# A change to a kernel

A Trainium2 kernel in raw Bass. Each change is traced through the code before it is run; then its result is given, and at the end why.

## The inputs

From the reference program:

~~~python
kernel_name = 'mk_conv_seq_d2_conv_nchw256_7ca1c2'
~~~

The reference program's inputs, by name, type and shape:

~~~text
x: float32 [4, 256, 64, 64]
L0_conv_w1: float32 [16, 256]
L0_conv_b1: float32 [16]
L1_conv_weights: float32 [256, 256, 3, 3]
L1_conv_gamma: float32 [256]
L1_conv_beta: float32 [256]
~~~

## The kernel

This version passes the check below. Parts that the changes do not touch are left out, as marked.

~~~python
from contextlib import ExitStack
import numpy as np
import concourse.bass as bass
from concourse import mybir
F32 = mybir.dt.float32
F32R = mybir.dt.float32r
BF16 = mybir.dt.bfloat16
I16 = mybir.dt.int16
ALU = mybir.AluOpType
ACT = mybir.ActivationFunctionType
AX = mybir.AxisListType
ds = bass.ds
NB, C, H, W = 4, 256, 64, 64
N = H * W
CT = C // 128
KF = 16
KE = 3 * KF
KS = KE + 2
S0 = 64
MT = N // 128
QC = 512
QT = QC // 128
CH = N // QC
NT = NB * CH
GM = 2
G = MT // GM
NG = NT * G
GW = GM * QC
SU = 2 * G
LAG = 24
RP = 3
SL = N // 512
FW = 512
FU = N // (2 * FW)
XP = 6
XB = 3
XG = MT // 4
DEN = 10.0
EPS = 1e-5
TAPS = 9
PW = W + 2
UR = 16
UN = H // UR
UP = UR // 2
VK = 4
VLEN = VK * CT * UP * PW
PADLEN = CT * (UR + 2) * PW
def v_view(t):
    return t[:, 0:VLEN].rearrange("p (k c r w) -> p k c r w", k=VK, c=CT, w=PW)
def pad_view(t):
    return t[:, 0:PADLEN // 2].bitcast(BF16).rearrange("p (c r w) -> p c r w", c=CT, w=PW)
def load_x2(sp, x2d, b, to, sems):
    view = x2d.rearrange("(b t p n) -> b t p n", t=CT, p=128, n=N)
    per = UR * W
    for k in range(UN):
        for c in range(CT):
            sp.dma_start(to[:, c, k * per:(k + 1) * per], view[b, c, :, k * per:(k + 1) * per]
                         ).then_inc(sems[k], 16)
def sign_unit(nc, act, b, u, r, r_in, due, pads, signed, tiles=range(CT)):
    lo, hi = max(u * UR - 1, 0), min((u + 1) * UR + 1, H)
    for k in range(lo // UR, (hi - 1) // UR + 1):
        act.wait_ge(r_in[k], due)
    row = lo - (u * UR - 1)
    for c in tiles:
        nc.scalar.activation(pads[u % 2][:, c, row:row + hi - lo, 1:1 + W],
                             r[:, c, lo * W:hi * W].rearrange("p (h w) -> p h w", w=W),
                             ACT.Sign).then_inc(signed, 1)
def transform_unit(nc, pad, v, v_done):
    d = [pad[:, :, k:k + 2 * UP - 1:2, :] for k in range(4)]
    nc.gpsimd.tensor_tensor(v[:, 0], d[0], d[2], ALU.subtract)
    nc.gpsimd.tensor_tensor(v[:, 1], d[1], d[2], ALU.add)
    nc.gpsimd.tensor_tensor(v[:, 2], d[2], d[1], ALU.subtract)
    nc.gpsimd.tensor_tensor(v[:, 3], d[1], d[3], ALU.subtract).then_inc(v_done, 1)
def attention(nc, x, xt, w1r, cols, wn, wt, rd, x2d, T0, shared):
    xn, An, Bn, fw, tab, wk, al, sems = shared
    w_in, w_signed, wk_done, al_done, r0_in, pad_zero, signed, v_done, x2_stored = sems
    pads = [pad_view(fw), pad_view(tab)]
    V = [v_view(An), v_view(Bn)]
    sw = [xn[:, c, TAPS * C:TAPS * C * 3 // 2].bitcast(BF16).rearrange("p (t o) -> p t o", o=C) for c in range(CT)]
    with ExitStack() as ctx:
        def sb(name, shape, dt):
            return ctx.enter_context(nc.sbuf_tensor(name, shape, dt))
        def ps(name, shape, dt=F32):
            return ctx.enter_context(nc.psum_tensor(name, shape, dt))
        def sem(name):
            return ctx.enter_context(nc.semaphore(name))
        T = [T0, sb("T1", [128, N], F32R)]
        U = [sb(f"U{k}", [128, QC], F32R) for k in range(2)]
        xh = sb("xh", [128, MT, C], F32R)
        xl = sb("xl", [128, MT, C], F32R)
        P = sb("P", [128, 2, GW], F32)
        Ph = sb("Ph", [128, RP, GW], F32R)
        Pl = sb("Pl", [128, RP, GW], F32R)
        xres = sb("xres", [128, 2, CT, QC], F32)
        tc = sb("tc", [128, CT, QC], F32)
        R = sb("R", [128, QC], F32)
# ... lines 97 to 149 left out
        r_in = sem("r_in")
# ... lines 151 to 161 left out
        x2_done = sem("x2_done")
# ... lines 163 to 167 left out
        PA = G * (NT - 1)
        UH = LAG - 2
        def unit_count(v):
            return v + 1 - UH if v >= 2 * UH else v // 2 + 1
        def unit_at(v):
            t, w = divmod(v, SU)
            pair, half = divmod(w, 2)
            j, i = divmod(pair, QT)
            return t, 2 * j + half, i
        HEAD_F = {0: (0, 1, 2), 4: (3,)}
        HEAD_HL = {0: (0, 1), 2: (2,), 4: (3,)}
        steps = [divmod(n, G) for n in range(-LAG, NG)]
        xb = x.rearrange("(b t p n) -> b p t n", t=CT, p=128, n=N)
        def projected(t, g):
            b, q = divmod(t, CH)
            if t >= 0 and b < NB - 1 and 1 <= q <= FU and g == 5:
                return (b + 1) * FU + q - 1
            return None
        def part_groups(t):
            if t == NT - 1:
                return (1, 2, 3, 4, 5, 6)
            if t % CH == 0:
                return (2, 5, 8, 11, 12, 13)
            if t % CH == CH - 1:
                return (1, 2, 3, 6, 9, 12)
            return (1, 3, 5, 7, 12, 13)
        def split_at(t, g):
            b, q = divmod(t, CH)
            if t < 0 or q not in (0, CH - 1):
                return None
            n = g + (G if q == 0 else 0) - 3
            nxt = b if q == 0 else b + 1
            if n % 3 == 2 or not 0 <= n // 3 < XG or not 0 < nxt < NB:
                return None
            return 2 * (nxt * XG + n // 3) + n % 3
        block = ctx.enter_context(nc.Block())
        @block.sync
        def _(sp):
            def load_piece(s):
                if s >= XP:
                    sp.wait_ge(f_filled, 2 * ((s - XP) // 2 + 1))
                b, sl = divmod(s, SL)
                sp.dma_start(xp[s % XP], xb[b, :, :, sl * 512:(sl + 1) * 512]).then_inc(xp_in[s % XP], 16)
            def load_xt(m):
                if m >= XB:
                    sp.wait_ge(xl_done, 2 * (m - XB + 1))
                at = m * (4 * 128 * C)
                sp.dma_start(landed[m % XB].rearrange("p k c -> p (k c)"),
                             xt[at:at + 4 * 128 * C].rearrange("(p n) -> p n", p=128)).then_inc(xt_in[m % XB], 16)
            def load_res(t):
                b, q = divmod(t, CH)
                if t >= 2:
                    sp.wait_ge(x2_stored, 16 * (t - 1))
                sp.dma_start(xres[:, t % 2], xb[b, :, :, q * QC:(q + 1) * QC]).then_inc(xres_in[t % 2], 16)
            def f_rows(s):
                b, k = divmod(s, FU)
                if b >= 2:
                    sp.wait_ge(e_done, (b - 1) * CH * G)
                sp.wait_ge(hl_done, s + 1)
                for base, landed_in in ((S0, ts_in), (0, te_in)):
                    for j in range(2):
                        at = (2 * k + j) * 512
                        sp.dma_start(T[b % 2][base:base + KS, at:at + 512].bitcast(F32),
                                     hl[s % 2][j * S0:j * S0 + KS, :]).then_inc(landed_in[s % 2], 16)
            def scan_rows(t):
# ... lines 233 to 245 left out
                for to, at in ((0, 0), (1, 2), (2, 1)):
                    sp.dma_start(U[t % 2][S0 + to * KF:S0 + (to + 1) * KF, :].bitcast(F32),
                                 src[row + at * KF:row + (at + 1) * KF, s]).then_inc(us_in[t % 2], 16)
            def energy_rows(t):
                sp.wait_ge(us_in[t % 2], 48 * (t // 2 + 1))
                if t >= 2:
                    sp.wait_ge(e_done, G * (t - 1))
                sp.dma_start(U[t % 2][0:KE, :].bitcast(F32), U[t % 2][S0:S0 + KE, :].bitcast(F32)).then_inc(ue_in[t % 2], 16)
            def shift_rows(t):
                sp.wait_ge(row_done, t + 1)
                for j in range(4):
                    sp.dma_start(U[t % 2][KE:KS, :].bitcast(F32).rearrange("k (i c) -> k i c", i=QT)[
                        :, :, j * 32:(j + 1) * 32], rows_t[j * 32:j * 32 + 2 * QT, :]).then_inc(row_in, 16)
                if t >= 1:
                    sp.wait_ge(r_in, 16 * t)
                for j in range(4):
                    sp.dma_start(rd.rearrange("(i c) -> i c", i=QT)[:, j * 32:(j + 1) * 32],
                                 rows_t[j * 32 + 2 * QT:j * 32 + 3 * QT, :]).then_inc(rd_out, 16)
            def load_r(t):
                sp.wait_ge(rd_out, 64 * (t + 1))
                if t >= 1:
                    sp.wait_ge(top_done, CT * t)
                    sp.wait_ge(scaled, CT * t)
                sp.dma_start(R[:], rd.rearrange("(o n) -> o n", o=1).to_broadcast([128, QC])).then_inc(r_in, 16)
            def store_x2(t):
                b, q = divmod(t, CH)
                sp.wait_ge(x2_done, CT * (t + 1))
                sp.dma_start(x2d.rearrange("(b t p n) -> b p t n", t=CT, p=128, n=N)[b, :, :, q * QC:(q + 1) * QC],
                             xres[:, t % 2]).then_inc(x2_stored, 16)
            sp.dma_start(w1s, w1r.rearrange("(t p) k -> p t k", p=128)).then_inc(w1_in, 16)
            load_piece(0)
# ... lines 277 to 336 left out
            def project(s, bank):
                for k in range(2 * s, 2 * s + 2):
                    pe.wait_ge(xp_in[k % XP], 16 * (k // XP + 1))
                for c in range(CT):
                    for j in range(2):
                        mm = pe.matmul(bank[j * S0:(j + 1) * S0, 0:512], w1s[:, c, :], xp[(2 * s + j) % XP][:, c, :],
                                       start=c == 0, stop=c == CT - 1)
                        if c == CT - 1:
                            mm.then_inc(f_filled, 1)
            def energy(e, k):
                t, g = divmod(e, G)
                b = t // CH
                m = g * GM + k
                return pe.matmul(ee[:, k * QC:(k + 1) * QC], T[b % 2][0:KS, m * 128:(m + 1) * 128],
                                 U[t % 2][0:KS, :], start=True, stop=True)
            def scan(v):
                t, j, i = unit_at(v)
                if v // 2 >= UH + 1:
                    pe.wait_ge(bsum_done, unit_count(v - 2))
                elif v % 2 == 0:
                    pe.wait_ge(bsum_done, (UH - 1) // 3 * 3 + 1)
                pe.matmul(sc[v % 2], U[t % 2][S0:S0 + KE, i * 128:(i + 1) * 128],
                          T[t // CH % 2][S0:S0 + KE, j * 512:(j + 1) * 512], start=True, stop=True).then_inc(s_done, 1)
            def scan_wide(u):
                t, j, i = unit_at(2 * u)
                if u >= 3:
                    pe.wait_ge(bsum_done, u - 2)
                for k in range(2):
                    mm = pe.matmul(wide[u % 3][:, k * 512:(k + 1) * 512],
                                   U[t % 2][S0:S0 + KE, i * 128:(i + 1) * 128],
                                   T[t // CH % 2][S0:S0 + KE, (j + k) * 512:(j + k + 1) * 512], start=True, stop=True)
                mm.then_inc(s_done, 1)
            def attend(t, g, c, i, half):
                k, w, p = ((0, xh, Ph), (0, xl, Ph), (1, xh, Ph), (1, xl, Ph), (0, xh, Pl), (1, xh, Pl))[i]
                s = (t * G + g) % RP
                rows = slice(half * 64, (half + 1) * 64)
                to = (acc_t, acc_b)[half][c]
                return pe.matmul(to[:, :], w[rows, g * GM + k, c * 128:(c + 1) * 128], p[rows, s, k * QC:(k + 1) * QC],
                                 start=g == 0 and i == 0, stop=g == G - 1 and i == 5)
# ... lines 376 to 446 left out
        def _(act):
            def exps(e):
                act.wait_ge(e_done, e + 1)
                if e >= 2:
                    act.wait_ge(pl_done, e - 1)
                mm = nc.scalar.activation(P[:, e % 2, :], ee[:], ACT.Exp)
                if e < PA:
                    mm.then_inc(p_done, 1)
                else:
                    act.wait_ge(av_done, 2 * (e - RP + 1))
                    nc.scalar.activation(Ph[:, e % RP, :], ee[:], ACT.Exp).then_inc(p_done, 1)
            def block_sum(v, to):
                t, j, i = unit_at(v)
                w = j * QT + i
                act.wait_ge(nmax_done, unit_count(v))
                nc.scalar.activation(to, to, ACT.Exp, bias=nb[:, t % 2, w:w + 1],
                                     accum_out=bsum[:, t % 2, w:w + 1]).then_inc(bsum_done, 1)
            def copy_bottom(t, c):
                if c == 0:
                    act.wait_ge(acc_done, 2 * (t + 1))
                else:
                    act.wait_ge(av_done, 2 * G * (t + 1))
                if t > 0:
                    act.wait_ge(x2_done, CT * (t - 1) + c + 1)
                nc.scalar.copy(tb[:, c, :], acc_b[c][:]).then_inc(bot_done, 1)
            def copy_f(s, bank):
                act.wait_ge(f_filled, 2 * (s + 1))
                if s >= 2:
                    act.wait_ge(hl_done, s - 1)
                nc.scalar.activation(Fp[s % 2][0:S0 + KS, :], bank[0:S0 + KS, 0:512], ACT.Identity,
                                     bias=col[0:S0 + KS, 0:1]).then_inc(fp_done, 1)
            act.wait_ge(fill_done, 1)
            nc.scalar.activation(dd[:, 0:1], sr[:, 31:32], ACT.Exp)
            act.wait_ge(col_in, 16)
            for t, g in steps:
                n = t * G + g
# ... lines 483 to 497 left out
                if g == 8 and 0 <= t + 1 < NT:
                    act.wait_ge(dd_done, t + 2)
                    nc.scalar.activation(wg[:], dd[:], ACT.Exp).then_inc(wg_done, 1)
                if projected(t, g) is not None:
                    copy_f(projected(t, g), ee)
                h = split_at(t, g)
                if h is not None:
                    m, p = divmod(h, 2)
                    b, k = divmod(h, 2 * XG)
                    act.wait_ge(xt_in[m % XB], 16 * (m // XB + 1))
                    act.wait_ge(av_done, 2 * ((b * CH - 1) * G + k + 1))
                    nc.scalar.copy(xh[:, 2 * k:2 * k + 2, :], landed[m % XB][:, 2 * p:2 * p + 2, :]).then_inc(xh_done, 1)
                if t == NT - 2 and g in (8, 10):
                    c = g // 2 - 4
                    act.wait_ge(w_in, 16 * CT)
                    nc.scalar.activation(sw[c].rearrange("p t o -> p (t o)"), xn[:, c, 0:TAPS * C],
                                         ACT.Sign).then_inc(w_signed, 1)
                if t == NT - 1 and 7 <= g < 11:
                    k, c = divmod(g - 7, CT)
                    act.wait_ge(pad_zero, 2)
                    sign_unit(nc, act, 0, k, xn, r0_in, 32, pads, signed, (c,))
        @block.vector
        def _(dve):
            def split_f(s):
                dve.wait_ge(fp_done, s + 1)
                rows = slice(0, S0 + KS)
                nc.vector.tensor_copy(f1[s % 2][rows, :].bitcast(F32R), Fp[s % 2][rows, :]).then_inc(f1_done, 1)
                dve.wait_ge(f1_done, s + 1)
                if s >= 2:
# ... lines 527 to 531 left out
                nc.vector.scalar_tensor_tensor(hl[s % 2][rows, :].bitcast(F32R), f1[s % 2][rows, :], col[rows, 1:2],
                                               Fp[s % 2][rows, :], ALU.mult, ALU.add).then_inc(hl_done, 1)
            def block_max(v, of):
                t, j, i = unit_at(v)
                w = j * QT + i
                dve.wait_ge(s_done, unit_count(v))
                nc.vector.tensor_reduce(nb[:, t % 2, w:w + 1], of, AX.X, ALU.max,
                                        negate=True).then_inc(nmax_done, 1)
            def lower(e):
                if e < PA:
                    dve.wait_ge(ph_done, e + 1)
                else:
                    dve.wait_ge(p_done, e + 1)
                if e >= RP:
                    dve.wait_ge(av_done, 2 * (e - RP + 1))
                nc.vector.tensor_tensor(Pl[:, e % RP, :], P[:, e % 2, :], Ph[:, e % RP, :].bitcast(F32),
                                        ALU.subtract).then_inc(pl_done, 1)
            def scale_top(t, c):
                dve.wait_ge(r_in, 16 * (t + 1))
                if c == 0:
                    dve.wait_ge(acc_done, 2 * (t + 1))
                else:
                    dve.wait_ge(av_done, 2 * G * (t + 1))
                if t > 0:
                    dve.wait_ge(joined, CT * (t - 1) + c + 1)
                nc.vector.tensor_tensor(tc[:, c, :], acc_t[c][:], R[:], ALU.mult).then_inc(top_done, 1)
            def finish(c):
                t = NT - 1
                d = CT * t + c
                scale_top(t, c)
                dve.wait_ge(x2_done, d)
                nc.vector.tensor_tensor(tb[:, c, :], acc_b[c][:, :], R[:], ALU.mult).then_inc(scaled, 1)
                dve.wait_ge(scaled, d + 1)
                dve.wait_ge(top_done, d + 1)
                nc.vector.tensor_tensor(tb[:, c, :], tb[:, c, :], tc[:, c, :], ALU.add).then_inc(joined, 1)
                dve.wait_ge(joined, d + 1)
                dve.wait_ge(xres_in[t % 2], 16 * (t // 2 + 1))
                nc.vector.tensor_tensor(xres[:, t % 2, c, :], tb[:, c, :], xres[:, t % 2, c, :],
                                        ALU.add).then_inc(x2_done, 1)
            def row_max(t):
                dve.wait_ge(nmax_done, unit_count(SU * (t + 1) - 1))
# ... lines 573 to 578 left out
                nc.vector.tensor_tensor(dd[:].rearrange("p (j i) -> p j i", i=QT),
                                        negm[:].rearrange("p (o i) -> p o i", o=1).to_broadcast([128, SL, QT]),
                                        nb[:, t % 2, :].rearrange("p (j i) -> p j i", i=QT),
                                        ALU.subtract).then_inc(dd_done, 1)
            def row_weights(t):
                dve.wait_ge(wg_done, t + 1)
# ... lines 585 to 592 left out
            def row_sum(t):
                dve.wait_ge(wd_done, t + 1)
                nc.vector.tensor_reduce(den[:], wd[:].rearrange("p (j i) -> p i j", i=QT), AX.X,
                                        ALU.add).then_inc(den_done, 1)
                dve.wait_ge(den_done, t + 1)
                nc.vector.reciprocal(sr[:, 2 * QT:3 * QT], den[:]).then_inc(stat_done, 1)
                dve.wait_ge(stat_done, t + 1)
                if t > 0:
                    dve.wait_ge(row_in, 64 * t)
                    dve.wait_ge(rd_out, 64 * t)
                nc.vector.transpose(rows_t[:], sr[:]).then_inc(row_done, 1)
            def make_weights(c, part):
                rows = [sw[c][:, 3 * k:3 * k + 3, :] for k in range(3)]
                if part == 0:
                    dve.wait_ge(w_signed, c + 1)
                    dve.wait_ge(xl_done, 2 * NB * XG)
                    nc.vector.tensor_copy(wk[:, c, 0, :, :], rows[0])
                    nc.vector.tensor_copy(wk[:, c, 3, :, :], rows[2])
                    nc.vector.tensor_tensor(wk[:, c, 1, :, :], rows[0], rows[2], ALU.add).then_inc(outer_done, 1)
                if part == 1:
                    dve.wait_ge(outer_done, c + 1)
                    nc.vector.tensor_tensor(wk[:, c, 2, :, :], wk[:, c, 1, :, :], rows[1],
                                            ALU.subtract).then_inc(inner_done, 1)
                if part == 2:
                    dve.wait_ge(inner_done, c + 1)
# ... lines 618 to 657 left out
        @block.gpsimd
        def _(pool):
            nc.gpsimd.memset(sr[:], 0.0).then_inc(fill_done, 1)
            nc.gpsimd.memset(nb[:], 1e30).then_inc(fill_done, 1)
            nc.gpsimd.memset(bsum[:], 0.0).then_inc(fill_done, 1)
            def lower_x(h):
                m, p = divmod(h, 2)
                k = h % (2 * XG)
                tiles = slice(2 * k, 2 * k + 2)
                if m < XG:
                    pool.wait_ge(xt_in[m % XB], 16 * (m // XB + 1))
                    nc.gpsimd.tensor_copy(xh[:, tiles, :], landed[m % XB][:, 2 * p:2 * p + 2, :]).then_inc(xh_done, 1)
                pool.wait_ge(xh_done, h + 1)
                nc.gpsimd.tensor_tensor(xl[:, tiles, :], landed[m % XB][:, 2 * p:2 * p + 2, :],
                                        xh[:, tiles, :].bitcast(F32), ALU.subtract).then_inc(xl_done, 1)
            def round_p(e):
                pool.wait_ge(p_done, e + 1)
                if e >= RP:
                    pool.wait_ge(av_done, 2 * (e - RP + 1))
                nc.gpsimd.tensor_copy(Ph[:, e % RP, :], P[:, e % 2, :]).then_inc(ph_done, 1)
            def scale_bottom(t, c):
                pool.wait_ge(r_in, 16 * (t + 1))
                pool.wait_ge(bot_done, CT * t + c + 1)
                nc.gpsimd.tensor_tensor(tb[:, c, :], tb[:, c, :], R[:], ALU.mult).then_inc(scaled, 1)
            def join(t, c):
                pool.wait_ge(scaled, CT * t + c + 1)
                pool.wait_ge(top_done, CT * t + c + 1)
                nc.gpsimd.tensor_tensor(tb[:, c, :], tb[:, c, :], tc[:, c, :], ALU.add).then_inc(joined, 1)
            def add_x(t, c):
                pool.wait_ge(joined, CT * t + c + 1)
                pool.wait_ge(xres_in[t % 2], 16 * (t // 2 + 1))
                nc.gpsimd.tensor_tensor(xres[:, t % 2, c, :], tb[:, c, :], xres[:, t % 2, c, :],
                                        ALU.add).then_inc(x2_done, 1)
            for h in range(2 * XG):
                lower_x(h)
            for t, g in steps:
                n = t * G + g
                e = n + 2
                if 0 <= e < PA:
                    round_p(e)
                part = None
                if t >= 1 and g in part_groups(t):
                    part = part_groups(t).index(g)
                if part in (0, 1):
                    scale_bottom(t - 1, part)
                if part in (2, 4):
                    join(t - 1, part // 4)
                if part in (3, 5):
                    add_x(t - 1, part // 5)
                h = split_at(*divmod(n - 1, G))
                if h is not None:
                    lower_x(h)
                if t == NT - 2 and g == 4:
                    pool.wait_ge(f_filled, 2 * NB * FU)
                    for k in range(2):
                        nc.gpsimd.memset((fw, tab)[k][:], 0.0).then_inc(pad_zero, 1)
                if t == NT - 1 and g in (9, 12):
                    k = g // 3 - 3
                    pool.wait_ge(signed, CT * (k + 1))
                    transform_unit(nc, pads[k], V[k], v_done)
def convolution(nc, gb, x2d, out, shared):
    SLOT = (0, 1, 2, 0)
    LAST = (1, 2, 3, 0)
    PIECE = UR * W
    xn, An, Bn, fw, tab, wk, al, sems = shared
    w_in, w_signed, wk_done, al_done, r0_in, pad_zero, signed, v_done, x2_stored = sems
    pads = [pad_view(fw), pad_view(tab)]
    V = [v_view(An), v_view(Bn)]
    wk_flat = wk[:, :, :, :, :].rearrange("p c k x o -> p (c k x o)")
    homes = [fw[:, 0:PIECE], tab[:, 0:PIECE]] + [
        t[:, m * 2 * PIECE:(m + 1) * 2 * PIECE].bitcast(F32) for t in (An, Bn, wk_flat) for m in range(2)]
    with ExitStack() as ctx:
        def sb(name, shape, dt):
            return ctx.enter_context(nc.sbuf_tensor(name, shape, dt))
        def sem(name):
            return ctx.enter_context(nc.semaphore(name))
        xr = [xn, sb("xr1", [128, CT, N], F32), sb("xr2", [128, CT, N], F32)]
        Y = sb("Y", [128, CT, NB * N], I16)
        m1 = sb("m1", [128, CT, UP * W], I16)
        plus = sb("plus", [128, UP * W], I16)
        minus = sb("minus", [128, UP * W], I16)
        none = sb("none", [128, CT, 1, PW], BF16)
        g2 = sb("g2", [128, 4], F32)
        st = sb("st", [128, CT, NB * UN * 2, 6], F32)
        mv = sb("mv", [128, CT, 2], F32)
        sm = sb("sm", [128, 12, CT], F32)
        eps = sb("eps", [128, 1], F32)
        pm = [[ctx.enter_context(nc.psum_tensor(f"pm{o}_{k}", [128, UP * W], F32)) for k in range(VK)]
              for o in range(CT)]
        g_in = sem("g_in")
        r_in = [r0_in] + [[sem(f"r_in{slot}_{k}") for k in range(UN)] for slot in (1, 2)]
        m_filled = sem("conv_filled")
        m1_done = sem("m1_done")
        half_done = sem("half_done")
        y_done = sem("y_done")
        edge_done = sem("edge_done")
        none_done = sem("none_done")
        stats_done = sem("stats_done")
        step = sem("step")
        aggregated = sem("aggregated")
        root_in = sem("root_in")
        root_done = sem("root_done")
        coef_done = sem("coef_done")
        home_in = sem("home_in")
        shift_added = sem("shift_added")
        r_done = sem("r_done")
        stored = sem("stored")
        block = ctx.enter_context(nc.Block())
        SM = (lambda k: sm[:, k, :])
        def pieces():
            for b in LAST:
                for c in range(CT):
                    for k in range(UN):
                        yield b, c, k, (xr[SLOT[b]][:, c, k * PIECE:(k + 1) * PIECE] if b else homes[c * UN + k])
        ORDER = (1, 2, 0, 3)
        @block.sync
        def _(sp):
            sp.dma_start(g2[:], gb).then_inc(g_in, 16)
            load_x2(sp, x2d, 1, xr[1], r_in[1])
            load_x2(sp, x2d, 2, xr[2], r_in[2])
            sp.wait_ge(signed, CT * UN)
            sp.wait_ge(x2_stored, 16 * NT)
            load_x2(sp, x2d, 3, xr[0], r_in[0])
            view = x2d.rearrange("(b t p n) -> b t p n", t=CT, p=128, n=N)
            for h, home in enumerate(homes):
                c, k = divmod(h, UN)
                if h == 0:
                    sp.wait_ge(v_done, NB * UN)
                if h == 2:
                    sp.wait_ge(m_filled, (NB * UN - 1) * CT * VK)
                if h == 4:
                    sp.wait_ge(m_filled, NB * UN * CT * VK)
                sp.dma_start(home, view[0, c, :, k * PIECE:(k + 1) * PIECE]).then_inc(home_in, 16)
            for n, (b, c, k, r) in enumerate(pieces()):
                sp.wait_ge(r_done, n + 1)
                sp.dma_start(out[b, c * 128:(c + 1) * 128, k * PIECE:(k + 1) * PIECE], r).then_inc(stored, 16)
            n = NB * CT * UN
            sp.wait_ge(stored, 16 * n)
        @block.gpsimd
        def _(pool):
            nc.gpsimd.memset(none[:], 0.0).then_inc(none_done, 1)
            pool.wait_ge(none_done, 1)
            def unit(U, u, edges):
                pool.wait_ge(m_filled, (U - 1) * (VK * CT))
                if u == 0:
                    nc.gpsimd.tensor_tensor(pads[0][:, :, 0:1, :], none[:], none[:], ALU.add).then_inc(edge_done, 1)
                    pool.wait_ge(edge_done, edges)
                if u == UN - 1:
                    nc.gpsimd.tensor_tensor(pads[1][:, :, UR + 1:UR + 2, :], none[:], none[:],
                                            ALU.add).then_inc(edge_done, 1)
                    pool.wait_ge(edge_done, edges)
                pool.wait_ge(signed, U * CT + CT)
                transform_unit(nc, pads[u % 2], V[u % 2], v_done)
            unit(2, 2, 0)
            unit(3, 3, 1)
            with pool.Fori(1, NB) as b:
                for u in range(UN):
                    unit(b * UN + u, u, b * 2 + (0 if u == 0 else 1))
        @block.scalar
        def _(act):
            for U in range(NB * UN):
                if U + 2 < NB * UN:
                    b, u = divmod(U + 2, UN)
                    act.wait_ge(v_done, U + 1)
                    sign_unit(nc, act, b, u, xr[SLOT[b]], r_in[SLOT[b]], 64 if b == 3 else 32, pads, signed)
                for o in range(CT):
                    n = U * CT + o
                    act.wait_ge(m_filled, VK * n + 1)
                    nc.scalar.copy(m1[:, o, :], pm[o][1][:]).then_inc(m1_done, 1)
            act.wait_ge(root_in, 1)
            nc.scalar.activation(SM(3), SM(2), ACT.Sqrt, bias=eps[:]).then_inc(root_done, 1)
            act.wait_ge(coef_done, 2)
            for b, c, k, r in pieces():
                if b:
                    act.wait_ge(r_in[SLOT[b]][k], 64 if b == 3 else 32)
                else:
                    act.wait_ge(home_in, 16 * len(homes))
                nc.scalar.activation(r, r, ACT.Identity, bias=sm[:, 9, c:c + 1]).then_inc(shift_added, 1)
        @block.tensor
        def _(pe):
            pe.wait_ge(wk_done, 1)
            with pe.Fori(0, NB * UN // 2) as h:
                for u in range(2):
                    pe.wait_ge(v_done, h * 2 + (u + 1))
                    for o in range(CT):
                        pe.wait_ge(y_done, h * (2 * CT) + (u * CT + o + 1))
                        for k in ORDER:
                            for c in range(CT):
                                for dx in range(3):
                                    mm = pe.matmul(pm[o][k][:], wk[:, c, k, dx, o * 128:(o + 1) * 128],
                                                   V[u][:, k, c, :, dx:dx + W],
                                                   start=c == 0 and dx == 0, stop=c == CT - 1 and dx == 2)
                            mm.then_inc(m_filled, 1)
        @block.vector
        def _(dve):
            nc.vector.memset(eps[:], EPS).then_inc(y_done, 2)
            dve.wait_ge(al_done, CT)
            dve.wait_ge(g_in, 16)
            count = [0]
            def then(ins):
                count[0] += 1
                ins.then_inc(step, 1)
                dve.wait_ge(step, count[0])
            then(nc.vector.tensor_scalar(SM(0), al[:], 1.0 / (C * TAPS), None, ALU.mult))
            then(nc.vector.tensor_tensor(SM(1), SM(0), SM(0), ALU.mult))
            then(nc.vector.tensor_tensor(SM(5), SM(0), g2[:, 0:2], ALU.mult))
            with dve.Fori(0, NB * UN // 2) as h:
                for u in range(2):
                    for o in range(CT):
                        n = u * CT + o
                        y = Y[:, o, ds(h * (2 * PIECE) + u * PIECE, PIECE)]
                        rows = y.rearrange("p (r two w) -> p r two w", two=2, w=W)
                        dve.wait_ge(m1_done, h * (2 * CT) + (n + 1))
                        dve.wait_ge(m_filled, h * (2 * CT * VK) + (n * VK + 2))
                        nc.vector.tensor_tensor(plus[:], pm[o][2][:], m1[:, o, :], ALU.add).then_inc(half_done, 1)
                        nc.vector.tensor_tensor(minus[:], m1[:, o, :], pm[o][2][:],
                                                ALU.subtract).then_inc(half_done, 1)
                        dve.wait_ge(half_done, h * (4 * CT) + (2 * n + 2))
                        dve.wait_ge(m_filled, h * (2 * CT * VK) + (n * VK + 3))
                        nc.vector.scalar_tensor_tensor(
                            rows[:, :, 0, :], plus[:].rearrange("p (r w) -> p r w", w=W), 0.5,
                            pm[o][0][:].rearrange("p (r w) -> p r w", w=W), ALU.mult, ALU.add)
                        dve.wait_ge(m_filled, h * (2 * CT * VK) + (n * VK + 4))
                        nc.vector.scalar_tensor_tensor(
                            rows[:, :, 1, :], minus[:].rearrange("p (r w) -> p r w", w=W), 0.5,
                            pm[o][3][:].rearrange("p (r w) -> p r w", w=W), ALU.mult, ALU.subtract
                        ).then_inc(y_done, 1)
                        dve.wait_ge(y_done, h * (2 * CT) + (n + 3))
                        for k in range(2):
                            nc.vector.bn_stats(st[:, o, ds(h * 4 + (u * 2 + k), 1), :].rearrange("p a s -> p (a s)"),
                                               Y[:, o, ds(h * (2 * PIECE) + (u * PIECE + k * 512), 512)]
                                               ).then_inc(stats_done, 1)
            dve.wait_ge(stats_done, NB * UN * CT * 2)
            for c in range(CT):
                nc.vector.bn_aggr(mv[:, c, :], st[:, c, :, :].rearrange("p a s -> p (a s)")).then_inc(aggregated, 1)
            dve.wait_ge(aggregated, CT)
            nc.vector.tensor_tensor(SM(2), SM(1), mv[:, :, 1], ALU.mult).then_inc(root_in, 1)
            dve.wait_ge(root_done, 1)
            then(nc.vector.reciprocal(SM(4), SM(3)))
            then(nc.vector.tensor_tensor(SM(7), SM(5), SM(4), ALU.mult))
            then(nc.vector.tensor_tensor(SM(8), SM(7), mv[:, :, 0], ALU.mult))
            nc.vector.tensor_tensor(SM(9), g2[:, 2:4], SM(8), ALU.subtract).then_inc(coef_done, 2)
            for n, (b, c, k, r) in enumerate(pieces()):
                dve.wait_ge(shift_added, n + 1)
                nc.vector.scalar_tensor_tensor(r, Y[:, c, b * N + k * PIECE:b * N + (k + 1) * PIECE],
                                               sm[:, 7, c:c + 1], r, ALU.mult, ALU.add).then_inc(r_done, 1)
def build(nc, x, xt, w1r, cols, wn, wt, gb, rd, x2d, out):
    with ExitStack() as ctx:
        def sb(name, shape, dt):
            return ctx.enter_context(nc.sbuf_tensor(name, shape, dt))
        def sem(name):
            return ctx.enter_context(nc.semaphore(name))
        with nc.sbuf_tensor("T0", [128, N], F32R) as T0:
            pass
        xn = sb("xn", [128, CT, N], F32)
        An = sb("An", [128, VLEN], BF16)
        Bn = sb("Bn", [128, VLEN], BF16)
        fw = sb("fw", [128, PADLEN // 2], F32)
        tab = sb("tab", [128, PADLEN // 2], F32)
        wk = sb("wk", [128, CT, VK, 3, C], BF16)
        al = sb("al", [128, CT], F32)
        sems = (sem("w_in"), sem("w_signed"), sem("wk_done"), sem("al_done"),
                [sem(f"r_in0_{k}") for k in range(UN)], sem("pad_zero"), sem("signed"), sem("v_done"),
                sem("x2_stored"))
        shared = (xn, An, Bn, fw, tab, wk, al, sems)
        attention(nc, x, xt, w1r, cols, wn, wt, rd, x2d, T0, shared)
        convolution(nc, gb, x2d, out, shared)
def kernel(x, L0_conv_w1, L0_conv_b1, L1_conv_weights, L1_conv_gamma, L1_conv_beta):
# ... lines 926 to 948 left out
    args = [nc.dram_tensor(n, a.shape, F32, kind="ExternalInput").ap() for n, a in arrays.items()]
    args.append(nc.dram_tensor("rd", (QC,), F32, kind="Internal").ap())
    args.append(nc.dram_tensor("x2", (NB * C * N,), F32, kind="Internal").ap())
    args.append(nc.dram_tensor("out", (NB, C, N), F32, kind="ExternalOutput").ap())
# ... lines 953 to 955 left out
~~~

## The check

Each version is built for the chip and then run in the instruction-level simulator with its race detector on. The run must end, and the outputs must be finite and agree with the reference within bounds. A version can fail by a data race, a semaphore race, a deadlock, NaN or inf, wrong values, a read of memory that it has not written, or a refusal by the build. The simulator fills memory that was never written with NaN and refuses most reads of bytes that still belong to an earlier tile. The race detector takes semaphore waits and drains, with what follows from them, as order. Queue order serves between TensorE's matmuls and transposes, except in the row-tile case below; on another engine it does not order a compute instruction's write after an earlier compute instruction's read, whatever the distance. It also counts as data races, when nothing orders them, two engines on one PSUM bank and 32-partition quadrant, reads included; two matmuls from different row tiles of one tiling mode into one bank and quadrant; and two Pool instructions in which different Q7 cores both read or both write the same 16 partitions, the cores being counted from each operand's start partition. A wait on an engine's compute instruction covers its earlier compute instructions. Most reads of SBUF or PSUM bytes last written under another tensor's name are refused, padding included.

## Change 1, to the kernel above

~~~diff
--- before.py
+++ after.py
@@ -45,6 +45,7 @@
 VK = 4
 VLEN = VK * CT * UP * PW
 PADLEN = CT * (UR + 2) * PW
+YX = VLEN - 3 * UR * W
 def v_view(t):
     return t[:, 0:VLEN].rearrange("p (k c r w) -> p k c r w", k=VK, c=CT, w=PW)
 def pad_view(t):
@@ -717,28 +718,30 @@
                     transform_unit(nc, pads[k], V[k], v_done)
 def convolution(nc, gb, x2d, out, shared):
     SLOT = (0, 1, 2, 0)
-    LAST = (1, 2, 3, 0)
     PIECE = UR * W
+    NU = NB * UN
     xn, An, Bn, fw, tab, wk, al, sems = shared
     w_in, w_signed, wk_done, al_done, r0_in, pad_zero, signed, v_done, x2_stored = sems
     pads = [pad_view(fw), pad_view(tab)]
-    V = [v_view(An), v_view(Bn)]
     wk_flat = wk[:, :, :, :, :].rearrange("p c k x o -> p (c k x o)")
-    homes = [fw[:, 0:PIECE], tab[:, 0:PIECE]] + [
-        t[:, m * 2 * PIECE:(m + 1) * 2 * PIECE].bitcast(F32) for t in (An, Bn, wk_flat) for m in range(2)]
+    spare = [fw[:, 0:PIECE], tab[:, 0:PIECE]]
+    homes = [t[:, m * 2 * PIECE:(m + 1) * 2 * PIECE].bitcast(F32) for t in (Bn, An, wk_flat) for m in range(2)] + spare
     with ExitStack() as ctx:
         def sb(name, shape, dt):
             return ctx.enter_context(nc.sbuf_tensor(name, shape, dt))
         def sem(name):
             return ctx.enter_context(nc.semaphore(name))
         xr = [xn, sb("xr1", [128, CT, N], F32), sb("xr2", [128, CT, N], F32)]
-        Y = sb("Y", [128, CT, NB * N], I16)
+        Yv = sb("Yv", [128, CT * NB * N + YX], I16)
+        Y = [Yv[:, o * NB * N:(o + 1) * NB * N] for o in range(CT)]
+        late = CT * NB * N - 3 * PIECE
+        V = [v_view(An), v_view(Bn), v_view(Yv[:, late:late + VLEN].bitcast(BF16))]
         m1 = sb("m1", [128, CT, UP * W], I16)
         plus = sb("plus", [128, UP * W], I16)
         minus = sb("minus", [128, UP * W], I16)
         none = sb("none", [128, CT, 1, PW], BF16)
         g2 = sb("g2", [128, 4], F32)
-        st = sb("st", [128, CT, NB * UN * 2, 6], F32)
+        st = sb("st", [128, CT, NU * 2, 6], F32)
         mv = sb("mv", [128, CT, 2], F32)
         sm = sb("sm", [128, 12, CT], F32)
         eps = sb("eps", [128, 1], F32)
@@ -753,23 +756,33 @@
         edge_done = sem("edge_done")
         none_done = sem("none_done")
         stats_done = sem("stats_done")
+        eps_done = sem("eps_done")
         step = sem("step")
         aggregated = sem("aggregated")
         root_in = sem("root_in")
         root_done = sem("root_done")
         coef_done = sem("coef_done")
-        home_in = sem("home_in")
+        home_in = [sem(f"home_in{h}") for h in range(2 * UN)]
         shift_added = sem("shift_added")
-        r_done = sem("r_done")
+        r_dve = sem("r_dve")
+        r_pool = sem("r_pool")
         stored = sem("stored")
         block = ctx.enter_context(nc.Block())
-        SM = (lambda k: sm[:, k, :])
-        def pieces():
-            for b in LAST:
-                for c in range(CT):
-                    for k in range(UN):
-                        yield b, c, k, (xr[SLOT[b]][:, c, k * PIECE:(k + 1) * PIECE] if b else homes[c * UN + k])
+        SM = (lambda k, c: sm[:, k, c:c + 1])
+        places = [(U, o) for U in range(NU - 3) for o in range(CT)]
+        places += [(NU - 3, 0), (NU - 2, 0), (NU - 1, 0), (NU - 2, 1), (NU - 3, 1), (NU - 1, 1)]
+        NP = len(places)
+        LAST0 = NP - 4
         ORDER = (1, 2, 0, 3)
+        pieces = []
+        for c in range(CT):
+            for b in (1, 2, 3):
+                for k in range(UN):
+                    pieces.append((b, c, k, xr[SLOT[b]][:, c, k * PIECE:(k + 1) * PIECE]))
+        for h in range(2 * UN):
+            pieces.append((0, h // UN, h % UN, homes[h]))
+        EARLY = 7
+        POOLED = (0, 2, 3, 5, 6)
         @block.sync
         def _(sp):
             sp.dma_start(g2[:], gb).then_inc(g_in, 16)
@@ -779,128 +792,171 @@
             sp.wait_ge(x2_stored, 16 * NT)
             load_x2(sp, x2d, 3, xr[0], r_in[0])
             view = x2d.rearrange("(b t p n) -> b t p n", t=CT, p=128, n=N)
-            for h, home in enumerate(homes):
+            def load_home(h):
                 c, k = divmod(h, UN)
-                if h == 0:
-                    sp.wait_ge(v_done, NB * UN)
-                if h == 2:
-                    sp.wait_ge(m_filled, (NB * UN - 1) * CT * VK)
-                if h == 4:
-                    sp.wait_ge(m_filled, NB * UN * CT * VK)
-                sp.dma_start(home, view[0, c, :, k * PIECE:(k + 1) * PIECE]).then_inc(home_in, 16)
-            for n, (b, c, k, r) in enumerate(pieces()):
-                sp.wait_ge(r_done, n + 1)
+                sp.dma_start(homes[h], view[0, c, :, k * PIECE:(k + 1) * PIECE]).then_inc(home_in[h], 16)
+            for n, (b, c, k, r) in enumerate(pieces):
+                if n == 4:
+                    sp.wait_ge(m_filled, (NP - 1) * VK)
+                    load_home(0)
+                    load_home(1)
+                if n == 7:
+                    sp.wait_ge(m_filled, NP * VK)
+                    sp.wait_ge(r_pool, len(POOLED))
+                    for h in range(2, 2 * UN):
+                        load_home(h)
+                if n in POOLED:
+                    sp.wait_ge(r_pool, POOLED.index(n) + 1)
+                else:
+                    sp.wait_ge(r_dve, n + 1 - sum(m < n for m in POOLED))
                 sp.dma_start(out[b, c * 128:(c + 1) * 128, k * PIECE:(k + 1) * PIECE], r).then_inc(stored, 16)
-            n = NB * CT * UN
-            sp.wait_ge(stored, 16 * n)
+            sp.wait_ge(stored, 16 * len(pieces))
         @block.gpsimd
         def _(pool):
             nc.gpsimd.memset(none[:], 0.0).then_inc(none_done, 1)
             pool.wait_ge(none_done, 1)
-            def unit(U, u, edges):
-                pool.wait_ge(m_filled, (U - 1) * (VK * CT))
+            edges = 0
+            for U in range(2, NU):
+                u = U % UN
+                if U >= 3:
+                    pool.wait_ge(m_filled, (U - 2) * (VK * CT))
                 if u == 0:
                     nc.gpsimd.tensor_tensor(pads[0][:, :, 0:1, :], none[:], none[:], ALU.add).then_inc(edge_done, 1)
+                    edges += 1
                     pool.wait_ge(edge_done, edges)
                 if u == UN - 1:
                     nc.gpsimd.tensor_tensor(pads[1][:, :, UR + 1:UR + 2, :], none[:], none[:],
                                             ALU.add).then_inc(edge_done, 1)
+                    edges += 1
                     pool.wait_ge(edge_done, edges)
                 pool.wait_ge(signed, U * CT + CT)
-                transform_unit(nc, pads[u % 2], V[u % 2], v_done)
-            unit(2, 2, 0)
-            unit(3, 3, 1)
-            with pool.Fori(1, NB) as b:
-                for u in range(UN):
-                    unit(b * UN + u, u, b * 2 + (0 if u == 0 else 1))
+                transform_unit(nc, pads[u % 2], V[U % 3], v_done)
+            for j, n in enumerate(POOLED):
+                b, c, k, r = pieces[n]
+                pool.wait_ge(shift_added, n + 1)
+                pool.wait_ge(r_in[SLOT[b]][k], 64 if b == 3 else 32)
+                nc.gpsimd.tensor_tensor(r, spare[j % 2], r, ALU.add).then_inc(r_pool, 1)
         @block.scalar
         def _(act):
-            for U in range(NB * UN):
-                if U + 2 < NB * UN:
-                    b, u = divmod(U + 2, UN)
-                    act.wait_ge(v_done, U + 1)
-                    sign_unit(nc, act, b, u, xr[SLOT[b]], r_in[SLOT[b]], 64 if b == 3 else 32, pads, signed)
-                for o in range(CT):
-                    n = U * CT + o
-                    act.wait_ge(m_filled, VK * n + 1)
-                    nc.scalar.copy(m1[:, o, :], pm[o][1][:]).then_inc(m1_done, 1)
-            act.wait_ge(root_in, 1)
-            nc.scalar.activation(SM(3), SM(2), ACT.Sqrt, bias=eps[:]).then_inc(root_done, 1)
-            act.wait_ge(coef_done, 2)
-            for b, c, k, r in pieces():
+            def copy_m(i):
+                act.wait_ge(m_filled, VK * i + 1)
+                if i >= 2:
+                    act.wait_ge(half_done, 2 * (i - 1))
+                nc.scalar.copy(m1[:, i % 2, :], pm[i % 2][1][:]).then_inc(m1_done, 1)
+            def root(c):
+                act.wait_ge(root_in, c + 1)
+                nc.scalar.activation(SM(3, c), SM(2, c), ACT.Sqrt, bias=eps[:]).then_inc(root_done, 1)
+            def add_shift(n):
+                b, c, k, r = pieces[n]
+                act.wait_ge(coef_done, c + 1)
+                if n in POOLED:
+                    j = POOLED.index(n)
+                    act.wait_ge(v_done, NU)
+                    if j >= 2:
+                        act.wait_ge(r_pool, j - 1)
+                    nc.scalar.activation(spare[j % 2], Y[c][:, b * N + k * PIECE:b * N + (k + 1) * PIECE], ACT.Identity,
+                                         bias=SM(9, c), scale=SM(7, c)).then_inc(shift_added, 1)
+                    return
                 if b:
                     act.wait_ge(r_in[SLOT[b]][k], 64 if b == 3 else 32)
                 else:
-                    act.wait_ge(home_in, 16 * len(homes))
-                nc.scalar.activation(r, r, ACT.Identity, bias=sm[:, 9, c:c + 1]).then_inc(shift_added, 1)
+                    act.wait_ge(home_in[c * UN + k], 16)
+                nc.scalar.activation(r, r, ACT.Identity, bias=SM(9, c)).then_inc(shift_added, 1)
+            for i, (U, o) in enumerate(places):
+                S = i // CT + 2
+                if i % CT == 0 and S < NU:
+                    b, u = divmod(S, UN)
+                    act.wait_ge(v_done, S - 1)
+                    sign_unit(nc, act, b, u, xr[SLOT[b]], r_in[SLOT[b]], 64 if b == 3 else 32, pads, signed)
+                copy_m(i)
+                if i == LAST0 + 1:
+                    root(0)
+                    for n in range(3):
+                        add_shift(n)
+                if i == LAST0 + 2:
+                    for n in range(3, 6):
+                        add_shift(n)
+                if i == LAST0 + 3:
+                    for n in range(6, 9):
+                        add_shift(n)
+            root(1)
+            for n in range(9, len(pieces)):
+                add_shift(n)
         @block.tensor
         def _(pe):
             pe.wait_ge(wk_done, 1)
-            with pe.Fori(0, NB * UN // 2) as h:
-                for u in range(2):
-                    pe.wait_ge(v_done, h * 2 + (u + 1))
-                    for o in range(CT):
-                        pe.wait_ge(y_done, h * (2 * CT) + (u * CT + o + 1))
-                        for k in ORDER:
-                            for c in range(CT):
-                                for dx in range(3):
-                                    mm = pe.matmul(pm[o][k][:], wk[:, c, k, dx, o * 128:(o + 1) * 128],
-                                                   V[u][:, k, c, :, dx:dx + W],
-                                                   start=c == 0 and dx == 0, stop=c == CT - 1 and dx == 2)
-                            mm.then_inc(m_filled, 1)
+            for i, (U, o) in enumerate(places):
+                pe.wait_ge(v_done, U + 1)
+                if i >= 2:
+                    pe.wait_ge(y_done, i - 1)
+                for k in ORDER:
+                    for c in range(CT):
+                        for dx in range(3):
+                            mm = pe.matmul(pm[i % 2][k][:], wk[:, c, k, dx, o * 128:(o + 1) * 128],
+                                           V[U % 3][:, k, c, :, dx:dx + W],
+                                           start=c == 0 and dx == 0, stop=c == CT - 1 and dx == 2)
+                    mm.then_inc(m_filled, 1)
         @block.vector
         def _(dve):
-            nc.vector.memset(eps[:], EPS).then_inc(y_done, 2)
+            nc.vector.memset(eps[:], EPS).then_inc(eps_done, 1)
             dve.wait_ge(al_done, CT)
             dve.wait_ge(g_in, 16)
+            dve.wait_ge(eps_done, 1)
             count = [0]
             def then(ins):
                 count[0] += 1
                 ins.then_inc(step, 1)
                 dve.wait_ge(step, count[0])
-            then(nc.vector.tensor_scalar(SM(0), al[:], 1.0 / (C * TAPS), None, ALU.mult))
-            then(nc.vector.tensor_tensor(SM(1), SM(0), SM(0), ALU.mult))
-            then(nc.vector.tensor_tensor(SM(5), SM(0), g2[:, 0:2], ALU.mult))
-            with dve.Fori(0, NB * UN // 2) as h:
-                for u in range(2):
-                    for o in range(CT):
-                        n = u * CT + o
-                        y = Y[:, o, ds(h * (2 * PIECE) + u * PIECE, PIECE)]
-                        rows = y.rearrange("p (r two w) -> p r two w", two=2, w=W)
-                        dve.wait_ge(m1_done, h * (2 * CT) + (n + 1))
-                        dve.wait_ge(m_filled, h * (2 * CT * VK) + (n * VK + 2))
-                        nc.vector.tensor_tensor(plus[:], pm[o][2][:], m1[:, o, :], ALU.add).then_inc(half_done, 1)
-                        nc.vector.tensor_tensor(minus[:], m1[:, o, :], pm[o][2][:],
-                                                ALU.subtract).then_inc(half_done, 1)
-                        dve.wait_ge(half_done, h * (4 * CT) + (2 * n + 2))
-                        dve.wait_ge(m_filled, h * (2 * CT * VK) + (n * VK + 3))
-                        nc.vector.scalar_tensor_tensor(
-                            rows[:, :, 0, :], plus[:].rearrange("p (r w) -> p r w", w=W), 0.5,
-                            pm[o][0][:].rearrange("p (r w) -> p r w", w=W), ALU.mult, ALU.add)
-                        dve.wait_ge(m_filled, h * (2 * CT * VK) + (n * VK + 4))
-                        nc.vector.scalar_tensor_tensor(
-                            rows[:, :, 1, :], minus[:].rearrange("p (r w) -> p r w", w=W), 0.5,
-                            pm[o][3][:].rearrange("p (r w) -> p r w", w=W), ALU.mult, ALU.subtract
-                        ).then_inc(y_done, 1)
-                        dve.wait_ge(y_done, h * (2 * CT) + (n + 3))
-                        for k in range(2):
-                            nc.vector.bn_stats(st[:, o, ds(h * 4 + (u * 2 + k), 1), :].rearrange("p a s -> p (a s)"),
-                                               Y[:, o, ds(h * (2 * PIECE) + (u * PIECE + k * 512), 512)]
-                                               ).then_inc(stats_done, 1)
-            dve.wait_ge(stats_done, NB * UN * CT * 2)
-            for c in range(CT):
+            then(nc.vector.tensor_scalar(sm[:, 0, :], al[:], 1.0 / (C * TAPS), None, ALU.mult))
+            then(nc.vector.tensor_tensor(sm[:, 1, :], sm[:, 0, :], sm[:, 0, :], ALU.mult))
+            then(nc.vector.tensor_tensor(sm[:, 5, :], sm[:, 0, :], g2[:, 0:2], ALU.mult))
+            def output(i):
+                U, o = places[i]
+                p = pm[i % 2]
+                rows = Y[o][:, U * PIECE:(U + 1) * PIECE].rearrange("p (r two w) -> p r two w", two=2, w=W)
+                dve.wait_ge(m1_done, i + 1)
+                dve.wait_ge(m_filled, i * VK + 2)
+                nc.vector.tensor_tensor(plus[:], p[2][:], m1[:, i % 2, :], ALU.add).then_inc(half_done, 1)
+                nc.vector.tensor_tensor(minus[:], m1[:, i % 2, :], p[2][:], ALU.subtract).then_inc(half_done, 1)
+                dve.wait_ge(half_done, 2 * i + 2)
+                dve.wait_ge(m_filled, i * VK + 3)
+                nc.vector.scalar_tensor_tensor(
+                    rows[:, :, 0, :], plus[:].rearrange("p (r w) -> p r w", w=W), 0.5,
+                    p[0][:].rearrange("p (r w) -> p r w", w=W), ALU.mult, ALU.add)
+                dve.wait_ge(m_filled, i * VK + 4)
+                nc.vector.scalar_tensor_tensor(
+                    rows[:, :, 1, :], minus[:].rearrange("p (r w) -> p r w", w=W), 0.5,
+                    p[3][:].rearrange("p (r w) -> p r w", w=W), ALU.mult, ALU.subtract).then_inc(y_done, 1)
+                dve.wait_ge(y_done, i + 1)
+                for k in range(2):
+                    at = U * PIECE + k * 512
+                    nc.vector.bn_stats(st[:, o, U * 2 + k, :], Y[o][:, at:at + 512]).then_inc(stats_done, 1)
+            def coefficients(c, seen):
+                dve.wait_ge(stats_done, seen)
                 nc.vector.bn_aggr(mv[:, c, :], st[:, c, :, :].rearrange("p a s -> p (a s)")).then_inc(aggregated, 1)
-            dve.wait_ge(aggregated, CT)
-            nc.vector.tensor_tensor(SM(2), SM(1), mv[:, :, 1], ALU.mult).then_inc(root_in, 1)
-            dve.wait_ge(root_done, 1)
-            then(nc.vector.reciprocal(SM(4), SM(3)))
-            then(nc.vector.tensor_tensor(SM(7), SM(5), SM(4), ALU.mult))
-            then(nc.vector.tensor_tensor(SM(8), SM(7), mv[:, :, 0], ALU.mult))
-            nc.vector.tensor_tensor(SM(9), g2[:, 2:4], SM(8), ALU.subtract).then_inc(coef_done, 2)
-            for n, (b, c, k, r) in enumerate(pieces()):
+                dve.wait_ge(aggregated, c + 1)
+                nc.vector.tensor_tensor(SM(2, c), SM(1, c), mv[:, c, 1:2], ALU.mult).then_inc(root_in, 1)
+                dve.wait_ge(root_done, c + 1)
+                then(nc.vector.reciprocal(SM(4, c), SM(3, c)))
+                then(nc.vector.tensor_tensor(SM(7, c), SM(5, c), SM(4, c), ALU.mult))
+                then(nc.vector.tensor_tensor(SM(8, c), SM(7, c), mv[:, c, 0:1], ALU.mult))
+                nc.vector.tensor_tensor(SM(9, c), g2[:, 2 + c:3 + c], SM(8, c), ALU.subtract).then_inc(coef_done, 1)
+            def scale_add(n):
+                b, c, k, r = pieces[n]
                 dve.wait_ge(shift_added, n + 1)
-                nc.vector.scalar_tensor_tensor(r, Y[:, c, b * N + k * PIECE:b * N + (k + 1) * PIECE],
-                                               sm[:, 7, c:c + 1], r, ALU.mult, ALU.add).then_inc(r_done, 1)
+                nc.vector.scalar_tensor_tensor(r, Y[c][:, b * N + k * PIECE:b * N + (k + 1) * PIECE],
+                                               SM(7, c), r, ALU.mult, ALU.add).then_inc(r_dve, 1)
+            for i in range(NP):
+                output(i)
+                if i == LAST0:
+                    coefficients(0, 2 * (LAST0 + 1))
+                if i == LAST0 + 1:
+                    scale_add(1)
+                if i == LAST0 + 2:
+                    scale_add(4)
+            coefficients(1, 2 * NP)
+            for n in range(EARLY, len(pieces)):
+                scale_add(n)
 def build(nc, x, xt, w1r, cols, wn, wt, gb, rd, x2d, out):
     with ExitStack() as ctx:
         def sb(name, shape, dt):
~~~

### Trace

1. The hunks, in order.
   - `YX` = 4224 - 3072 = 1152 is added.
   - `LAST` goes. `homes` now starts with Bn, then An, wk and `spare` (fw, tab).
   - `Y` becomes two slices of `Yv` (33920 I16 per partition), and V gets a third buffer inside it from `late` = 29696.
   - New semaphores are `eps_done`, eight `home_in`, `r_dve` and `r_pool`. `places` and `pieces` are new lists.
   - Sync: home loads sit between output stores, which wait on `r_pool` or `r_dve`.
   - Pool: `Fori` is unrolled, the fill wait becomes `(U - 2) * (VK * CT)` for U >= 3, V rotates by three, and five final adds are added.
   - ACT: per-channel root, and shifts into `spare`.
   - PE: walks `places`.
   - DVE: unrolled outputs, per-channel coefficients.

2. Space and `Yv` overlap. The growth is 1152 * 2 = 2304 bytes, which is small. `late + VLEN` = 33920 ends exactly at the tensor's end. V[2] covers the Y[1] units 13, 14 and 15 at late+0, +1024 and +2048. Its users are U = 2, 5, 8, 11, 14. `places` ends 26:(13,0), 27:(14,0), 28:(15,0), 29:(14,1), 30:(13,1), 31:(15,1).
   - Does `output(29)` write Y[1] unit 14 while place 29 still reads V[2]? The first write waits for `i * VK + 3`, when k = 1, 2, 0 are done. The write covers late+1024 to 2048, and k = 3 starts at late+3168. The remaining reader is disjoint.
   - Units 13 and 15 are written at places 30 and 31, after place 29. Reads of Y[1] follow those writes under the same name `Yv`. Closed.

3. V rotation on Pool against PE.
   - U=2 writes V[2], which has no convolution reader yet.
   - U=3 writes V[0] after m_filled >= 8, so unit 0 is finished.
   - U=9 waits for 56, units 0 to 6; its predecessor is 6.
   - U=15 waits for 104 = 26 places, units 0 to 12; its predecessor is 12. V is safe.

4. Sign writes into the pads. At i = 0, S = 2 waits v_done >= 1; at i = 10, S = 7 waits 6; at i = 26, S = 15 waits 14. Each means the transform of S-2, the earlier reader of that pad, has finished. Attention leaves `signed` at 4, so U=2 waits for 6, and U=6 for 14. Closed.

5. PSUM and m1. PE waits `y_done >= i - 1` for i >= 2, so output i-2 has finished with the four banks. ACT reads bank 1 after `VK * i + 1`, while PE writes another bank. m1 reuse waits `half_done >= 2 * (i - 1)`, the two reads of output i-2. plus/minus reuse follows `y_done >= i`. Closed.

6. Edge writes on Pool. These follow the shortened wait. Is an edge row overwritten only after the previous transform has read it? The stated check does not order a Pool write after an earlier Pool read by queue.
   - U=3: the write is to row 17 of pads[1]. The last reader, U=1, was in the attention block: its v_done 2 is awaited by PE before m_filled reaches 16, but only 8 is awaited here. The ordering there rests on the boundary between blocks.
   - U=4: the write is to row 0 of pads[0], last read by transform 2. The wait m_filled >= 16 gives only v_done 2. However, U=3's `pool.wait_ge(edge_done, edges)` is on a later Pool instruction than transform 2, and a wait covers earlier ones. Closed for U=4, and likewise for U=8 and 12.
   - U=7: the write is `pads[1][:, :, UR + 1:UR + 2, :]`, row 17. Transform 5 read it through `d[3]`, rows 3, 5, ..., 17, in its last instruction, the one that raises v_done to 6.

7. Every order reaching the U=7 edge.
   - `pool.wait_ge(m_filled, 40)`: units 0 to 4, places 0 to 9. PE has waited for v_done up to 5, which is transform 4.
   - U=6 waited `signed >= 14`, raised by sign S=6, which waited v_done >= 5: again transform 4.
   - Could place 9 bring in more through its y_done wait? It needs y_done 8, output(7) and m1_done 8, that is ACT at i=7. ACT asks for v_done 6 only at i=10, for S=7. Nothing.
   - The previous edge_done wait was at U=4, before transform 5.
   - `signed >= 16`, which would carry v_done 6, is awaited after the edge write, so it is too late.
   The old wait at U=7 was (7-1)*8 = 48, including unit 5 and hence v_done 6. The new wait lost that. Transform 5's read of row 17 and the edge write at U=7 have no order between them. The Trainium skill says a Pool instruction's completion gates only what waits on its semaphore and does not hold back the next Pool instruction. Each core serves the same partitions in both instructions here, but the stated detector does not take that queue order for a write after a read. The same gap recurs at U=11 (transform 9) and U=15 (transform 13).

8. Tail buffers. `spare[0]` and `spare[1]` are written by ACT after v_done 16, so all pad reads are over; reuse for j >= 2 waits `r_pool >= j - 1`. Pool waits `shift_added` and the x2 piece. The home loads into fw/tab wait for r_pool 5. Home 0 and 1 go to Bn after 31 places; place 31 reads V[0], which is An. An and wk are loaded after 32. These are ordered.

9. Deadlock and coefficients. ACT at i=29 runs `root(0)`, needing root_in from DVE after `output(28)`, whose m1 copy came earlier. DVE's `scale_add(1)` after output(29) needs shift 2; ACT's first three shifts need coef_done 1 and reach it. `scale_add(4)` needs shift 5; j=2 and j=3 need r_pool 1 and 2, which Pool gives after shifts 1 and 3. There is no cycle. Channel 0 is complete at place 28, and stats_done 58 covers it. `SM(9, c)`, eps and the scale are each awaited before being read. Scale and bias are [128,1] operands, which ACTIVATE accepts.

10. Weighing. Values, space and progress look sound. The overlay of V[2] on Y, the riskiest-looking access, is closed by ORDER and `places`. The one fault is the pad edge row: from U=7 on, Pool's write after its own read lost its order when the wait shrank by one unit. It is missing on every schedule, so the forecast is a reported data race.

Verdict before the run: it fails with a data race (chance of passing: 12 in 100).

### Result

The version failed with a data race.

~~~text
RaceCondition: Single-core race (core 0)
WRITE(Yv) without proper synchronization with prior op READ(xres) that updates x2_stored to 512, but this WRITE only waited on x2_stored >= 480. The prior op is SDMA packets on HWDGE queue of SP (qSPDynamicHW) engines 0,1,2,3,4,5,6,7,8,9,10,11,12,13,14,15 (#621 on engine 0).
Prior Instruction I-1129 :  SP DMACopy wait:S[x2_done]>=64 out=[dt.float32@x2_set+3149312:[[4096, 128], [524288, 2], [1, 512]]] in=[dt.float32@xres_set+1024:[[2048, 128], [512, 2], [1, 512]]] queue=qSPDynamicHW mode=Copy oob_is_err=True cce_op=AluOpType.bypass single_packet=False ant_dge_precooked=True  update:S[x2_stored]+=16
Current Instruction I-29855 :  PL TensorTensor wait:S[signed]>=6 out=[dt.bfloat16@Yv_set+29696:[[33920, 128], [1, 1056]]] in=[dt.bfloat16@fw_set:[[2376, 128], [1188, 2], [132, 8], [1, 66]], dt.bfloat16@fw_set+132:[[2376, 128], [1188, 2], [132, 8], [1, 66]]] op=AluOpType.subtract 
~~~

## Trying a fix

The prior op is the last `store_x2`, t = 31: it reads `xres[:, 1]` (`xres_set+1024`) and raises `x2_stored` to 512. The current one is Pool's first subtract of unit 2 into V[2], `Yv_set+29696`; 480 is all its order carries. By the printed sizes, after the shared tensors `xres[:, 1]` takes bytes 122880 to 126976, and V[2] starts at 65536 + 59392 = 124928. The line placing V[2] at `late` brings this early write there; `signed` >= 6 says nothing of the store. SP's wait for 512 orders only SP's loads. A repair can make Pool wait for 512 before unit 2; moving V[2] out of `Yv` would lose the overlay. The pad gap of step 7 is separate: at units 7, 11 and 15 the row-17 write needs `v_done` >= U - 1, placed beside that write so that the shorter fill wait stays.

~~~diff
--- before.py
+++ after.py
@@ -817,4 +817,5 @@
             pool.wait_ge(none_done, 1)
             edges = 0
+            pool.wait_ge(x2_stored, 16 * NT)
             for U in range(2, NU):
                 u = U % UN
@@ -826,4 +827,5 @@
                     pool.wait_ge(edge_done, edges)
                 if u == UN - 1:
+                    pool.wait_ge(v_done, U - 1)
                     nc.gpsimd.tensor_tensor(pads[1][:, :, UR + 1:UR + 2, :], none[:], none[:],
                                             ALU.add).then_inc(edge_done, 1)
~~~

All 32 stores raise `x2_stored` to exactly 512, and none depends on the convolution, so Pool's wait ends and orders V[2] after the last read of `xres`. At units 3, 7, 11 and 15 `v_done` >= U - 1 covers transform U - 2, already issued on Pool, so no cycle arises. The remaining risk is another attention access in left-out lines under V[2] or the shifted small tensors, or a later fault in the tail; the traced orders there hold. Chance of passing: 82 in 100.

The patched version passed the check.

The run confirms that the two waits together pass the check; it tests neither alone, and the pad wait answers no reported race. The version was not run on a chip. The patch cures the fault and gives up the overlap of the last store with unit 2's transform; at U = 3 the pad wait adds little if the block boundary orders. "orders only SP's loads" is too narrow: batch 3's signs wait for those loads.

## Why change 1 failed

The deciding rule comes from the message and the stated check: a compute write into bytes that an earlier DMA reads must be ordered after that DMA's completion by waits or drains, or what follows from them, and a change of tensor name gives no such order. The Trainium skill's DMA page says that only the full 16 of a transfer shows its completion.

In the passing kernel `V` was only `An` and `Bn`. The bytes of `xres[:, 1]` lay under `Y` units 12 and 13 of channel tile 1, and those that V[2] now shares with it under unit 13. Their outputs followed transforms whose signs, for batch 3, wait for r_in 64, and those loads come after SP's `sp.wait_ge(x2_stored, 16 * NT)`. Moving the first write of those bytes to unit 2 went ahead of that chain.

A chip could be harmed too: the transfer runs independently of Pool, so x2 could receive transform values (not run).

The trace in hindsight. Data race was the right kind, but reached by another cause than the one reported. Step 3 missed it: "U=2 writes V[2], which has no convolution reader yet" is true but asks only about convolution, so its closing "V is safe" is false. Step 10 is false in "The one fault": the U=2 write is another, met earlier. That V[2] on Y "is closed by ORDER and `places`" holds, but only for the convolution's own accesses; it says nothing of `xres` under the same bytes. Step 6 leaned for U=3 on "the boundary between blocks"; the message shows that the boundary does not order this DMA read, which leaves open whether it orders the engines' own accesses.

Step 7's second fault recounts correctly: 40 gives v_done 5, while 6 is needed. No run reports it; the patched version removes it with `pool.wait_ge(v_done, U - 1)`.

To carry over. When a change places an early-written buffer in a tensor allocated after another section's tensors are released, trace its first write against that section's last accesses to those bytes, DMA reads included. For a DMA ahead of a compute write, require on a path that reaches the writing engine its full completion count, or another wait or drain from which its completion follows.
